# A change to a kernel

A Trainium2 kernel in raw Bass for eight cores. Each change is traced through the code before it is run; then its result is given, and at the end why.

## The inputs

From the reference program:

~~~python
kernel_name = 'mk_adj_preln_d1_adj_r2_3fd27f'
_drawn_inputs = setup_inputs
def setup_inputs(seed: int=0):
    np.random.seed(seed)
    _w = jnp.asarray
    def _rec_inputs():
        import jax
        import jax.numpy as jnp
        _gk = jax.random.key(seed)
        x = -9.29e-06 + 0.01 * jax.random.normal(jax.random.fold_in(_gk, 1), (8192, 128), jnp.float32)
        _a = jax.random.bernoulli(jax.random.fold_in(_gk, 2), 0.000976562, (8192, 8192))
        _af = _a.astype(jnp.float32)
        adj = _af
        return (x, adj)
    x, adj = _rec_inputs()
    def _L0_gnn_setup():
        import jax, jax.numpy as jnp
        import numpy as np
        N = 2048
        IN_C = 128
        OUT_C = 128
        H = 4
        D = OUT_C // H
        C_CURV = 1.0
        EPS = 1e-15
        MAX_TANH_ARG = 1.0 - 1e-05
        NEG_INF = -1e+30
        def logmap0(x, c):
            sqrt_c = jnp.sqrt(c)
            xn = jnp.maximum(jnp.linalg.norm(x, axis=-1, keepdims=True), EPS)
            arg = jnp.minimum(sqrt_c * xn, MAX_TANH_ARG)
            return jnp.arctanh(arg) * x / (sqrt_c * xn)
        def expmap0(v, c):
            sqrt_c = jnp.sqrt(c)
            vn = jnp.maximum(jnp.linalg.norm(v, axis=-1, keepdims=True), EPS)
            return jnp.tanh(sqrt_c * vn) * v / (sqrt_c * vn)
        key = jax.random.key(seed)
        k_x, k_adj, k_w, k_al, k_ar = jax.random.split(key, 5)
        x = 0.01 * jax.random.normal(k_x, (N, IN_C), dtype=jnp.float32)
        adj = (jax.random.uniform(k_adj, (N, N)) < 0.004).astype(jnp.float32)
        lim_w = float(np.sqrt(6.0 / (IN_C + OUT_C)))
        W = jax.random.uniform(k_w, (OUT_C, IN_C), minval=-lim_w, maxval=lim_w, dtype=jnp.float32)
        lim_a = float(np.sqrt(6.0 / (H + D)))
        a_l = jax.random.uniform(k_al, (H, D), minval=-lim_a, maxval=lim_a, dtype=jnp.float32)
        a_r = jax.random.uniform(k_ar, (H, D), minval=-lim_a, maxval=lim_a, dtype=jnp.float32)
        bias = jnp.zeros((OUT_C,), dtype=jnp.float32)
        return {'x': x, 'adj': adj, 'W': W, 'a_l': a_l, 'a_r': a_r, 'bias': bias}
    _L0_gnn_all = _L0_gnn_setup()
    _L0_gnn_in = {k: v for k, v in _L0_gnn_all.items() if k in ('W', 'a_l', 'a_r', 'bias')}
    del _L0_gnn_all
    return {'x': x, 'adj': adj, 'L0_gnn_W': _L0_gnn_in['W'], 'L0_gnn_a_l': _L0_gnn_in['a_l'], 'L0_gnn_a_r': _L0_gnn_in['a_r'], 'L0_gnn_bias': _L0_gnn_in['bias']}
def setup_inputs(seed=0):
    import zlib
    import numpy as np
    out = dict(_drawn_inputs(seed))
    spreads = {'L0_gnn_bias': (0.0, 0.1)}
    factors = {}
    for name, (base, spread) in spreads.items():
        noise = np.random.default_rng([zlib.crc32(name.encode()), seed]).standard_normal(out[name].shape)
        drawn = base * np.exp(spread * noise) if base else spread * noise
        out[name] = jnp.asarray(drawn.astype(out[name].dtype))
    for name, factor in factors.items():
        out[name] = (out[name] * factor).astype(out[name].dtype)
    return out
~~~

## The kernel

This version passes the check below. Parts that the changes do not touch are left out, as marked.

~~~python
from contextlib import ExitStack
import concourse.bass as bass
from concourse import mybir
P = 128
ALU = mybir.AluOpType
ACT = mybir.ActivationFunctionType
AX = mybir.AxisListType.X
F32 = mybir.dt.float32
BF16 = mybir.dt.bfloat16
I32 = mybir.dt.int32
U32 = mybir.dt.uint32
NCORES = 8
HEADS = 4
BITS = 8
SEG = 64
SLOTS = 24
NEAR = 10
LANE = 4
LANES = 3
PEEL = 3
ROUNDS = SLOTS // 8
CHUNK = 1024
ADJ_RING = 12
SIGN_RING = 8
MAX_TANH_ARG = 1.0 - 1e-05
EPS_LN = 1e-05
EPS_NORM = 1e-15
NEG = -1e30
class Steps:
    def __init__(self, eng, sem):
        self.eng, self.sem, self.n = eng, sem, 0
    def done(self, ins):
        self.n += 1
        ins.then_inc(self.sem, 1)
        return self.n
    def wait(self):
        self.eng.wait_ge(self.sem, self.n)
    def step(self, ins):
        self.done(ins)
        self.wait()
def build(nc, x, adj, weights_d, bias, packw_d, posrow_d, onesrow_d, lanerow_d, selfent_d, ltri_d, allones_d, iota_d, out):
    N, D = x.shape
    T = N // P
    OWN = adj.shape[0] // P
    WORDS = N // BITS
    NCH = N // CHUNK
    BPC = CHUNK // WORDS
    CHUNKS = OWN * NCH
    NSEG = WORDS // SEG
    CANDS = NSEG * 8
    HD = D // HEADS
    ROW = D + HEADS
    RW = ROW + HEADS
    HW = ROW + 1
    QUADS = T // 4
    PIECE = 8
    NPIECE = T // PIECE
    RT_RING = 8
    EXPO = 127 * WORDS
    ENTRIES = PEEL * SLOTS
    NEAR_ROUNDS = -(-NEAR // 8)
    REACH = NEAR + LANE * LANES
    AT_EL, AT_ROW, AT_LANE = LANE, LANE + HEADS, LANE + HEADS + 1
    TOLD = AT_LANE + LANES
    PAD = 4.0 * EXPO
    LAST = OWN - 1
    PARTS = ((0, 40), (40, 64))
    GROUPS = ((0, 3), (3, 6), (6, 8))
    MOST = 3
    OUTS = ((0, 6), (6, 8))
    EARLY, LATE = range(len(OUTS))
    ROOTS_AFTER_QUAD, LOGS_AFTER_QUAD = 11, 13
    ACT_RELUS, DVE_RELUS = 2, 1
    EARLY_SIGNS = {8: 0, 10: 1, 12: 2, 13: 3, 14: 4, 15: 5}
    HELD = 20
    RANK_AT, TOLD_AT, TOPS_AT, MAXIMA_AT, DENS_AT = 0, 16, 32, 0, 64
    BATCHES = ((0, 1), (1, 2), (2, 3), (3, 4), (4, 5), (5, 6), (6, 7), (7, 8))
    LANES_IN, ATTEND_IN = (3, 6, None), (5, None, None)
    table = nc.dram_tensor("table", (N, HW), F32, kind="Internal").ap()
    with ExitStack() as ctx:
        def sb(name, shape, dt=F32):
            return ctx.enter_context(nc.sbuf_tensor(name, shape, dt))
        def ps(name, shape, dt=F32):
            return ctx.enter_context(nc.psum_tensor(name, shape, dt))
        def sem(name):
            return ctx.enter_context(nc.semaphore(name))
        weights = sb("weights", [P, 2 * P + 2 * HEADS + RW])
        ident, wraw = weights[:, 0:P], weights[:, P:2 * P]
        ablk, waug = weights[:, 2 * P:2 * P + 2 * HEADS], weights[:, 2 * P + 2 * HEADS:]
        packw = sb("packw", [P, BITS, P], BF16)
# ... lines 91 to 102 left out
        X = sb("X", [P, T, D])
        r_own = sb("r_own", [P, OWN, D])
        H = sb("H", [P, T, HW])
# ... lines 106 to 113 left out
        FIRST = GROUPS[0][1]
        GG = sb("GG", [P, FIRST * NEAR + len(GROUPS) * LANE, HW])
# ... lines 116 to 118 left out
        GX = Xflat[:, OWN * D:OWN * D + (OWN - FIRST) * NEAR * HW].rearrange("p (k r) -> p k r", r=HW)
# ... lines 120 to 147 left out
        ends = r_own
# ... lines 149 to 163 left out
        vsum = sb("vsum", [P, D])
# ... lines 165 to 187 left out
        po = ps("po", [P, 2, 512])
# ... lines 189 to 233 left out
        summed = sem("summed")
        sums_kept = sem("sums_kept")
# ... lines 236 to 271 left out
        def by_head(ap):
            return ap.rearrange("p (h d) -> p h d", h=HEADS)
        def along(ap, n):
            return ap.unsqueeze(2).broadcast_to([ap.shape[0], ap.shape[1], n])
        def rows_of(t):
            return GG[:, t * NEAR:(t + 1) * NEAR, :] if t < FIRST else GX[:, (t - FIRST) * NEAR:(t - FIRST + 1) * NEAR, :]
        def rows_of_group(g):
            t0, t1 = GROUPS[g]
            rows = GG[:, t0 * NEAR:t1 * NEAR, :] if t0 < FIRST else GX[:, (t0 - FIRST) * NEAR:(t1 - FIRST) * NEAR, :]
            return rows.rearrange("p (j k) r -> p j k r", k=NEAR)
        def lane_rows(g):
            return GG[:, FIRST * NEAR + g * LANE:FIRST * NEAR + (g + 1) * LANE, :]
        def r_of(t):
            return r_own[:, t, :] if t < OWN else X[:, t, :]
        def means_of(quad):
            return quad + 1 if quad < 2 else quad // 2 + 2
        def any_flagged(eng):
            eng.wait_ge(any_ready, 1)
            eng.nop(nofuse=True)
            return eng.value_load(anyi[0:1, 0:1], min_val=0, max_val=OWN)
        def po_of(quad):
            return po if quad % 2 == 0 else keys[:, 1, :].rearrange("p (b n) -> p b n", b=2)
        block = ctx.enter_context(nc.Block())
        @block.sync
        def _(sp):
            def load(i):
                sp.dma_start(X[:, i * PIECE:(i + 1) * PIECE, :].rearrange("p t c -> p (t c)"),
                             x_t[:, i * PIECE * D:(i + 1) * PIECE * D]).then_inc(x_landed[i], 16)
            def constants(*pairs):
                for dst, src in pairs:
                    sp.dma_start(dst, src).then_inc(const_landed, 16)
            for i in range(NPIECE):
                load(i)
            constants((packw[:, :, :], packw_d), (posrow[:, :], posrow_d), (onesrow[:, :], onesrow_d))
            for n in range(CHUNKS):
                if n == 4:
                    constants((lanerow[:, :, :, :], lanerow_d), (selfent[:, :], selfent_d), (ltri[:, :], ltri_d),
                              (allones[:, :], allones_d), (iota[:, :], iota_d),
                              (biasb[:, :], bias.unsqueeze(0).broadcast_to([P, D])))
                t, c = divmod(n, NCH)
                if n >= ADJ_RING:
                    sp.wait_ge(signed, n - ADJ_RING + 1)
                if n == HELD:
                    sp.wait_ge(table_stored, 16 * NPIECE)
                sp.dma_start(adjbuf[:, n % ADJ_RING, :], adj[t * P:(t + 1) * P, c * CHUNK:(c + 1) * CHUNK]) \
                    .then_inc(adj_landed[n % ADJ_RING], 16)
            for group, (t0, t1) in enumerate(OUTS):
                sp.wait_ge(out_ready, group + 1)
                sp.dma_start(out_t[:, t0:t1, :], o[:, t0:t1, :]).then_inc(out_stored, 16)
            sp.wait_ge(out_stored, 16 * len(OUTS))
            with sp.If(any_flagged(sp) > 0):
                for t in range(OWN):
                    sp.wait_ge(d_tile, 2 * t + 1)
                    sp.dma_start(d_pen, adj[t * P:(t + 1) * P, :]).then_inc(d_adj, 16)
                    sp.wait_ge(d_tile, 2 * t + 2)
                    sp.dma_start(out[t * P:(t + 1) * P, :], d_z).then_inc(d_stored, 16)
                    sp.wait_ge(d_stored, 16 * t + 16)
                    sp.sem_inc(d_answer, 1)
        @block.gpsimd
        def _(pool):
            nc.gpsimd.memset(GGflat[:, RT_RING * 4 * P:], 0.0).then_inc(rows_finite, 1)
            def relu(quad):
                pool.wait_ge(means_ready, means_of(quad))
                for t in range(4 * quad + ACT_RELUS + DVE_RELUS, 4 * quad + 4):
                    last = nc.gpsimd.tensor_scalar(r_of(t), X[:, t, :], nmean[:, t:t + 1], 0.0, ALU.add, ALU.max)
                last.then_inc(pool_relu_ready, 1)
            def store(part):
                t0, t1 = PARTS[part]
                pool.wait_ge(factors_ready, part + 1)
                for i in range(t0 // PIECE, t1 // PIECE):
                    pool.wait_ge(h_kept, (i + 1) * PIECE // 4)
                    nc.gpsimd.dma_start(table_t[:, i * PIECE * HW:(i + 1) * PIECE * HW],
                                        H[:, i * PIECE:(i + 1) * PIECE, :].rearrange("p t c -> p (t c)")) \
                        .then_inc(table_stored, 16)
            for quad in range(QUADS):
                relu(quad)
            store(0)
            store(1)
            pool.wait_ge(table_stored, 16 * NPIECE)
            pool.wait_ge(rows_finite, 1)
            def fetch(buf, index, done):
                for k in range(index.shape[1]):
                    nc.gpsimd.indirect_dma_start(
                        buf[:, k, :], None, table, bass.IndirectOffsetOnAxis(ap=index[:, k:k + 1], axis=0),
                        bounds_check=N - 1, oob_is_err=False).then_inc(done, 16)
            for g, (t0, t1) in enumerate(GROUPS):
                for t in range(t0, t1):
                    if t == LAST:
                        pool.wait_ge(vlists_ready, g + 1)
                        pool.nop(nofuse=True)
                        fetch(lane_rows(g), vidx[:, g, :], v_gathered[g])
                    pool.wait_ge(lists_ready, t + 1)
                    pool.nop(nofuse=True)
                    fetch(rows_of(t), idx[:, t, :], gathered[t])
                if t1 <= LAST:
                    pool.wait_ge(vlists_ready, g + 1)
                    pool.nop(nofuse=True)
                    fetch(lane_rows(g), vidx[:, g, :], v_gathered[g])
            for t in range(OWN):
                pool.wait_ge(gathered[t], 16 * NEAR)
            for g in range(len(GROUPS)):
                pool.wait_ge(v_gathered[g], 16 * LANE)
        @block.scalar
        def _(act):
            def sign(n):
                act.wait_ge(adj_landed[n % ADJ_RING], 16 * (n // ADJ_RING + 1))
                if n >= SIGN_RING:
                    act.wait_ge(packed, n - SIGN_RING + 1)
                nc.scalar.activation(signs[:, n % SIGN_RING, :], adjbuf[:, n % ADJ_RING, :], ACT.Sign,
                                     bias=neg_tiny[:, :]).then_inc(signed, 1)
            def root_of(part, k, src, ready):
                t0, t1 = PARTS[part]
                act.wait_ge(ready, part + 1)
                nc.scalar.activation(root[:, k, t0:t1], src[:, t0:t1], ACT.Sqrt).then_inc(root_ready, 1)
            loads = [0]
            def preload(func):
                nc.scalar.activation(junk[:, :], ones[:, :], func).then_inc(loaded, 1)
                loads[0] += 1
            def logs(part):
                t0, t1 = PARTS[part]
                act.wait_ge(arg_ready, part + 1)
                nc.scalar.activation(sm[:, 3, t0:t1], sm[:, 1, t0:t1], ACT.Ln, bias=1.0, scale=1.0) \
                    .then_inc(logs_ready, 1)
                nc.scalar.activation(sm[:, 2, t0:t1], sm[:, 1, t0:t1], ACT.Ln, bias=1.0, scale=-1.0) \
                    .then_inc(logs_ready, 1)
            def relu(quad):
                act.wait_ge(means_ready, means_of(quad))
                for t in range(4 * quad, 4 * quad + ACT_RELUS):
                    last = nc.scalar.activation(r_of(t), X[:, t, :], ACT.Relu, bias=nmean[:, t:t + 1])
                last.then_inc(relu_ready, 1)
            def keep_turned(quad):
                act.wait_ge(turned, quad + 1)
                if quad >= RT_RING:
                    act.wait_ge(projected, quad - RT_RING + 1)
                nc.scalar.copy(rTs[:, quad % RT_RING, :], pt[:, quad % 2, :]).then_inc(rT_ready, 1)
            def keep_rows(quad):
                act.wait_ge(projected, quad + 1)
                here = slice(4 * quad, 4 * quad + 4)
                got = po_of(quad)[:, :, 0:2 * RW].rearrange("p b (t c) -> p b t c", t=2)
                if quad < OWN // 4:
                    nc.scalar.copy(own_el[:, here, :].rearrange("p (b t) c -> p b t c", b=2), got[:, :, :, ROW:RW])
                nc.scalar.copy(H[:, here, 0:ROW].rearrange("p (b t) c -> p b t c", b=2), got[:, :, :, 0:ROW]) \
                    .then_inc(h_kept, 1)
# ... lines 415 to 440 left out
            logs(1)
            for n in range(len(EARLY_SIGNS), NCH):
                sign(n)
            def probs(g):
                J = GROUPS[g][1] - GROUPS[g][0]
                act.wait_ge(logits_ready, g + 1)
                nc.scalar.activation(prob[:, 0:J, :, :], lg[:, 0:J, :, :], ACT.Exp).then_inc(probs_ready, 1)
                act.wait_ge(vlogits_ready, g + 1)
                nc.scalar.activation(vprob[:, :, :], vlg[:, :, :], ACT.Exp).then_inc(vprobs_ready, 1)
            for n in range(NCH, CHUNKS):
                sign(n)
                t, c = divmod(n, NCH)
                if t in ATTEND_IN and c == 3:
                    probs(ATTEND_IN.index(t))
            def gates(group):
                t0, t1 = OUTS[group]
                act.wait_ge(o_ready, group + 1)
                nc.scalar.activation(gate[:, t0:t1, :], o[:, t0:t1, :], ACT.Sigmoid).then_inc(gate_ready, 1)
            def norms(group):
                t0, t1 = OUTS[group]
                act.wait_ge(gated, group + 1)
                for t in range(t0, t1):
                    nc.scalar.activation(gate[:, t, :], o[:, t, :], ACT.Square, accum_out=nrm[:, t:t + 1]) \
                        .then_inc(norms_summed, 1)
            def norm_roots(group):
                t0, t1 = OUTS[group]
                act.wait_ge(norms_summed, t1)
                nc.scalar.activation(root8[:, t0:t1], nrm[:, t0:t1], ACT.Sqrt).then_inc(norms_rooted, 1)
            def tanhs(group):
                t0, t1 = OUTS[group]
                act.wait_ge(norms_kept, group + 1)
                nc.scalar.activation(tanh8[:, t0:t1], norm8[:, t0:t1], ACT.Tanh).then_inc(tanh_ready, 1)
            def finish(group):
                gates(group)
                act.wait_ge(loaded, loads[0])
                preload(ACT.Sqrt)
                norms(group)
                norm_roots(group)
                act.wait_ge(loaded, loads[0])
                preload(ACT.Tanh)
                tanhs(group)
# ... lines 482 to 500 left out
        def _(pe):
            def multiply_weights():
                nc.tensor.matmul(po[:, 1, 0:2 * HEADS], wraw, ablk, start=True, stop=True).then_inc(w_turned, 1)
            def pack(n):
                t, c = divmod(n, NCH)
                if c == 0:
                    if t >= 2:
                        pe.wait_ge(keys_read, t - 1)
                    for half in range(WORDS // 512):
                        nc.tensor.matmul(keys[:, t % 2, half * 512:(half + 1) * 512],
                                         onesrow[:, :], posrow[:, half * 512:(half + 1) * 512],
                                         start=True, stop=False)
                pe.wait_ge(signed, n + 1)
                for k in range(BPC):
                    for half in range(WORDS // 512):
                        at = k * WORDS + half * 512
                        last = nc.tensor.matmul(keys[:, t % 2, half * 512:(half + 1) * 512],
                                                packw[:, c * BPC + k, :], signs[:, n % SIGN_RING, at:at + 512],
                                                start=False, stop=(c * BPC + k == BITS - 1))
                last.then_inc(packed, 1)
            def turn(quad):
                pe.wait_ge(relu_ready, quad + 1)
                pe.wait_ge(own_relu_ready, quad + 1)
                pe.wait_ge(pool_relu_ready, quad + 1)
                if quad >= 2:
                    pe.wait_ge(rT_ready, quad - 1)
                for j in range(4):
                    last = nc.tensor.transpose(pt[:, quad % 2, j * P:(j + 1) * P], r_of(quad * 4 + j), ident[:, :])
                last.then_inc(turned, 1)
            def project(quad):
                pe.wait_ge(rT_ready, quad + 1)
                if quad >= 2:
                    pe.wait_ge(h_kept, quad - 1)
                width = RW if quad < OWN // 4 else ROW
                for j in range(4):
                    last = nc.tensor.matmul(po_of(quad)[:, j // 2, j % 2 * RW:j % 2 * RW + width],
                                            rTs[:, quad % RT_RING, j * P:(j + 1) * P], waug[:, 0:width],
                                            start=True, stop=True)
                last.then_inc(projected, 1)
            pe.wait_ge(w_landed, 16)
# ... lines 541 to 543 left out
            for quad in range(QUADS):
                if quad + 1 < QUADS:
                    turn(quad + 1)
                project(quad)
                if quad == min(EARLY_SIGNS):
                    pe.wait_ge(const_landed, 16 * 9)
                if quad in EARLY_SIGNS:
                    pack(EARLY_SIGNS[quad])
            for n in range(len(EARLY_SIGNS), NCH):
                pack(n)
            pe.wait_ge(h_kept, QUADS)
            def sums(t, j, back_j):
                if t >= 2:
                    pe.wait_ge(sums_kept, t - 1)
                pe.wait_ge(weighted, t + 1)
                for k in range(0, NEAR, 4):
                    w = min(4, NEAR - k)
                    nc.tensor.matmul(po[:, t % 2, 0:w * D].rearrange("p (g c) -> p g c", g=w), ident[:, :],
                                     rows_of(t)[:, k:k + w, 0:D], start=(k == 0), stop=False)
                nc.tensor.matmul(po[:, t % 2, 2 * D:3 * D], ident[:, :], selfp[:, j, :], start=False, stop=False)
                nc.tensor.matmul(po[:, t % 2, 3 * D:4 * D], back_j, vsum[:, :], start=False, stop=True) \
                    .then_inc(summed, 1)
            def rank(g):
                n = (GROUPS[g][1] - GROUPS[g][0]) * LANES
                to = pt[:, 1, RANK_AT:RANK_AT + n]
                pe.wait_ge(more_made, g + 1)
                nc.tensor.matmul(to, ltri[:, :], more[:, 0:n], start=True, stop=False)
                for j in range(n - 1):
                    nc.tensor.matmul(to[:, j + 1:n], allones[:, :], more[:, j:j + 1].broadcast_to([P, n - 1 - j]),
                                     start=False, stop=False)
                nc.tensor.matmul(to, allones[:, :], zeros[:, 0:n], start=False, stop=True).then_inc(ranked, 1)
            def tell(g):
                t0, t1 = GROUPS[g]
                pe.wait_ge(placed, g + 1)
                for j in range(t1 - t0):
                    for c in range(LANES):
                        last = nc.tensor.matmul(pt[:, 1, TOLD_AT:TOLD_AT + TOLD], place[:, g % 2, j * LANES + c, :],
                                                far[:, t0 + j, c, :], start=(j == 0 and c == 0),
                                                stop=(t0 + j == t1 - 1 and c == LANES - 1))
                last.then_inc(told_moved, 1)
            def move_maxima(g):
                pe.wait_ge(maxima_ready, g + 1)
                pe.wait_ge(back_placed, g + 1)
                for j in range(GROUPS[g][1] - GROUPS[g][0]):
                    at = MAXIMA_AT + j * LANES * HEADS
                    last = nc.tensor.matmul(pt[:, 0, at:at + LANES * HEADS], back[:, g % 2, j * P:(j + 1) * P],
                                            vmaxima[:, :, :].rearrange("p c h -> p (c h)"), start=True, stop=True)
                last.then_inc(maxima_moved, 1)
            def move_largest(g):
                t0, t1 = GROUPS[g]
                pe.wait_ge(largest_ready, g + 1)
                for j in range(t1 - t0):
                    for c in range(LANES):
                        last = nc.tensor.matmul(pt[:, 1, TOPS_AT:TOPS_AT + HEADS], place[:, g % 2, j * LANES + c, :],
                                                largest[:, t0 + j, :], start=(j == 0 and c == 0),
                                                stop=(t0 + j == t1 - 1 and c == LANES - 1))
                last.then_inc(largest_moved, 1)
            def attend(g):
                t0, t1 = GROUPS[g]
                pe.wait_ge(vsums_ready, g + 1)
                for j in range(t1 - t0):
                    last = nc.tensor.matmul(pt[:, 0, DENS_AT + j * HEADS:DENS_AT + (j + 1) * HEADS],
                                            back[:, g % 2, j * P:(j + 1) * P], vden[:, :], start=True, stop=True)
                last.then_inc(vdens_moved, 1)
                for t in range(t0, t1):
                    sums(t, t - t0, back[:, g % 2, (t - t0) * P:(t - t0 + 1) * P])
            for n in range(NCH, CHUNKS):
                pack(n)
                t, c = divmod(n, NCH)
                if t in LANES_IN and c == 1:
                    rank(LANES_IN.index(t))
                if t in LANES_IN and c == 3:
                    tell(LANES_IN.index(t))
                if t in ATTEND_IN and c == 1:
                    move_maxima(ATTEND_IN.index(t))
                if t in ATTEND_IN and c == 3:
                    move_largest(ATTEND_IN.index(t))
                    attend(ATTEND_IN.index(t))
            rank(2)
            tell(2)
            move_maxima(1)
            move_largest(1)
            attend(1)
            pe.wait_ge(over_ready, 1)
            nc.tensor.matmul(keys[0:1, 0, 512:512 + OWN], ones[:, :], over[:, :], start=True, stop=True) \
                .then_inc(flags_counted, 1)
            move_maxima(2)
            move_largest(2)
            attend(2)
            with pe.If(any_flagged(pe) > 0):
                with pe.Fori(0, OWN):
                    with pe.Fori(0, T):
                        pe.wait_ge(d_block, 1)
                        pe.sem_clear(d_block)
                        for h in range(HEADS):
                            last = nc.tensor.matmul(po[:, 0, h * P:(h + 1) * P],
                                                    d_h[:, D + h:D + h + 1].broadcast_to([P, P]), ident[:, :],
                                                    start=True, stop=True)
                        last.then_inc(d_bcast, 1)
                        pe.wait_ge(d_weights, 1)
                        pe.sem_clear(d_weights)
                        for h in range(HEADS):
                            last = nc.tensor.transpose(pt[:, 0, h * P:(h + 1) * P], d_p[:, h * P:(h + 1) * P],
                                                       ident[:, :])
                        last.then_inc(d_turned, 1)
# ... lines 649 to 655 left out
        def _(dve):
            V = nc.vector
# ... lines 658 to 663 left out
            def keep_weights():
                dve.wait_ge(w_turned, 1)
                V.tensor_copy(waug[:, D:RW], po[:, 1, 0:2 * HEADS]).then_inc(waug_ready, 1)
            def statistics(t0, t1):
                for t in range(t0, t1):
                    st.done(V.bn_stats(bn[:, t, :], X[:, t, :]))
            def means(t0, t1):
                here = slice(t0, t1)
                dve.wait_ge(prep_step, st.n)
                st.step(V.tensor_tensor(nmean[:, here], bn[:, here, 1], bn[:, here, 4], ALU.add))
                V.tensor_scalar(nmean[:, here], nmean[:, here], -0.5, None, ALU.mult).then_inc(means_ready, 1)
            def relu(quad):
                dve.wait_ge(means_ready, means_of(quad))
                for t in range(4 * quad + ACT_RELUS, 4 * quad + ACT_RELUS + DVE_RELUS):
                    last = V.tensor_scalar(r_of(t), X[:, t, :], nmean[:, t:t + 1], 0.0, ALU.add, ALU.max)
                last.then_inc(own_relu_ready, 1)
            def relu_statistics(quad):
                dve.wait_ge(relu_ready, quad + 1)
                dve.wait_ge(own_relu_ready, quad + 1)
                dve.wait_ge(pool_relu_ready, quad + 1)
                for t in range(4 * quad, 4 * quad + 4):
                    st.done(V.bn_stats(rbn[:, t, :], r_of(t)))
            def norms2(part):
                t0, t1 = PARTS[part]
                s = [rbn[:, t0:t1, k] for k in range(6)]
                even, odd, spread = sm[:, 4, t0:t1], sm[:, 5, t0:t1], sm[:, 6, t0:t1]
                dve.wait_ge(prep_step, st.n)
                st.done(V.tensor_tensor(even, s[1], s[1], ALU.mult))
                st.done(V.tensor_tensor(odd, s[4], s[4], ALU.mult))
                st.step(V.tensor_tensor(spread, s[2], s[5], ALU.add))
                st.step(V.tensor_tensor(even, even, odd, ALU.add))
                V.scalar_tensor_tensor(norm2[:, t0:t1], even, D / 2, spread, ALU.mult, ALU.add).then_inc(norm2_ready, 1)
            def factors(part, stage):
# ... lines 697 to 707 left out
                elif stage == 1:
# ... lines 709 to 711 left out
                    st.step(V.tensor_scalar(n, n, EPS_NORM, None, ALU.max))
                    V.tensor_scalar(arg, n, MAX_TANH_ARG, None, ALU.min).then_inc(arg_ready, 1)
                    st.step(V.reciprocal(n, n))
                    st.done(V.tensor_tensor(n, n, sd, ALU.mult))
# ... lines 716 to 729 left out
            def extract(t):
                dve.wait_ge(packed, (t + 1) * NCH)
                dve.nop(nofuse=True)
                for s in range(NSEG):
                    last = V.max(cand[:, t, 8 * s:8 * s + 8], keys[:, t % 2, s * SEG:(s + 1) * SEG])
                last.then_inc(keys_read, 1)
            def topk(dst, src, scratch, first, end):
                for r in range(first, end):
                    if r:
                        dec.step(V.match_replace(scratch, dst[:, 8 * r - 8:8 * r], src if r == 1 else scratch, -1.0))
                    dec.step(V.max(dst[:, 8 * r:8 * r + 8], scratch if r else src))
            def decode(t0, t1):
                step, n = dec.step, t1 - t0
                dve.wait_ge(keys_read, t1)
                for t in range(t0, t1):
                    topk(words[:, t, :], cand[:, t, :], spare[:, t - t0, :], 0, ROUNDS)
                dec.done(V.tensor_scalar(keyi[:, 0:n, :], words[:, t0:t1, :], float(WORDS), None, ALU.mult))
                for r in range(PEEL):
                    left, after = (lefts[:, t0:t1, k * SLOTS:(k + 1) * SLOTS] for k in (r, r + 1))
                    step(V.tensor_scalar(topbit[:, 0:n, :], left.bitcast(I32), 0x7F800000, None, ALU.bitwise_and))
                    if r == 0:
                        dec.done(V.tensor_scalar(posi[:, 0:n, :], keyi[:, 0:n, :], WORDS - 1, None, ALU.bitwise_and))
                    step(V.tensor_tensor(after, left, topbit[:, 0:n, :].bitcast(F32), ALU.subtract))
                step(V.tensor_scalar(bitno[:, 0:n, :], lefts[:, t0:t1, 0:ENTRIES].bitcast(I32), 23,
                                     WORDS.bit_length() - 1, ALU.logical_shift_right, ALU.logical_shift_left))
                step(V.tensor_tensor(ents[:, 0:n, :].rearrange("p n (r s) -> p n r s", r=PEEL),
                                     bitno[:, 0:n, :].rearrange("p n (r s) -> p n r s", r=PEEL),
                                     posi[:, 0:n, :].unsqueeze(2).broadcast_to([P, n, PEEL, SLOTS]), ALU.add))
                for t in range(t0, t1):
                    mine = ents[:, t - t0, :]
                    step(V.scalar_tensor_tensor(mine, mine, selfent[:, t:t + 1], mine, ALU.not_equal, ALU.mult))
                    topk(top[:, t, :], mine, spare[:, t - t0, 0:ENTRIES], 0, NEAR_ROUNDS)
                step(V.tensor_scalar(pads[:, t0:t1, :], top[:, t0:t1, 0:NEAR], EXPO - 0.5, PAD, ALU.is_lt, ALU.mult))
                V.scalar_tensor_tensor(idx[:, t0:t1, :], top[:, t0:t1, 0:NEAR], float(-EXPO), pads[:, t0:t1, :],
                                       ALU.add, ALU.add).then_inc(lists_ready, n)
                for t in range(t0, t1):
                    topk(top[:, t, :], ents[:, t - t0, :], spare[:, t - t0, 0:ENTRIES], NEAR_ROUNDS, ROUNDS)
            def give_lanes(g):
                t0, t1 = GROUPS[g]
                J = t1 - t0
                lists = top[:, t0:t1, NEAR:REACH].rearrange("p j (c s) -> p j c s", s=LANE)
                at = dest[:, 0:J, :].rearrange("p j c -> p (j c)")
                dec.wait()
                V.tensor_scalar(more[:, 0:J * LANES].rearrange("p (j c) -> p j c", c=LANES), lists[:, :, :, 0],
                                EXPO - 0.5, None, ALU.is_gt).then_inc(more_made, 1)
                att.done(V.tensor_scalar(far[:, t0:t1, :, 0:LANE], lists, 1.0 - EXPO, 0.0, ALU.add, ALU.max))
                att.step(V.tensor_scalar(moref[:, 0:J, :], lists[:, :, :, 0], EXPO - 0.5, None, ALU.is_gt))
                att.done(V.tensor_scalar(nolane[:, t0:t1, :], moref[:, 0:J, :], -1.0, -NEG, ALU.add, ALU.mult))
                att.step(V.tensor_scalar(dest[:, 0:J, :], moref[:, 0:J, :], -4.0 * N, 4.0 * N + 1.0, ALU.mult, ALU.add))
                dve.wait_ge(ranked, g + 1)
                att.step(V.tensor_tensor(at, at, pt[:, 1, RANK_AT:RANK_AT + J * LANES], ALU.add))
                V.tensor_tensor(place[:, g % 2, 0:J * LANES, :], iota[:, 0:P].unsqueeze(1).broadcast_to([P, J * LANES, P]),
                                at.unsqueeze(2).broadcast_to([P, J * LANES, P]), ALU.is_equal).then_inc(placed, 1)
                att.done(V.scalar_tensor_tensor(lost[:, t0:t1, :], dest[:, 0:J, :], P + 0.5, moref[:, 0:J, :],
                                                ALU.is_gt, ALU.mult))
                dve.wait_ge(told_moved, g + 1)
                att.step(V.tensor_copy(told[:, g, :], pt[:, 1, TOLD_AT:TOLD_AT + TOLD]))
                att.step(V.tensor_scalar(vpads[:, g, :], told[:, g, 0:LANE], 0.5, PAD, ALU.is_lt, ALU.mult))
                V.scalar_tensor_tensor(vidx[:, g, :], told[:, g, 0:LANE], -1.0, vpads[:, g, :], ALU.add, ALU.add) \
                    .then_inc(vlists_ready, 1)
                V.tensor_scalar(back[:, g % 2, 0:J * P], iota[:, 0:J * P], told[:, g, AT_ROW:AT_ROW + 1], None,
                                ALU.is_equal).then_inc(back_placed, 1)
            def lane_logits(g):
                rows = lane_rows(g)
                dve.wait_ge(v_gathered[g], 16 * LANE)
                att.step(V.tensor_tensor(vlg[:, :, :], rows[:, :, D:ROW], rows[:, :, ROW:HW].broadcast_to([P, LANE, HEADS]),
                                         ALU.mult))
                att.step(V.tensor_tensor(vlg[:, :, :], vlg[:, :, :],
                                         told[:, g, AT_EL:AT_ROW].unsqueeze(1).broadcast_to([P, LANE, HEADS]), ALU.add))
                att.step(V.scalar_tensor_tensor(vlg[:, :, :], vlg[:, :, :], 0.2, vlg[:, :, :], ALU.mult, ALU.max))
                att.step(V.scalar_tensor_tensor(vlg[:, :, :], vpads[:, g, :].unsqueeze(2).broadcast_to([P, LANE, HEADS]),
                                                NEG / PAD, vlg[:, :, :], ALU.mult, ALU.add))
                att.step(V.tensor_reduce(vmax[:, :], vlg[:, :, :].rearrange("p k h -> p h k"), AX, ALU.max))
                V.tensor_tensor(vmaxima[:, :, :], told[:, g, AT_LANE:TOLD].unsqueeze(2).broadcast_to([P, LANES, HEADS]),
                                vmax[:, :].unsqueeze(1).broadcast_to([P, LANES, HEADS]), ALU.mult) \
                    .then_inc(maxima_ready, 1)
            def near_logits(g):
                t0, t1 = GROUPS[g]
                J = t1 - t0
# ... lines 809 to 820 left out
            def all_logits(g):
                t0, t1 = GROUPS[g]
                J = t1 - t0
                L, most = lg[:, 0:J, :, :], largest[:, t0:t1, :]
                dve.wait_ge(maxima_moved, g + 1)
                moved = pt[:, 0, MAXIMA_AT:MAXIMA_AT + J * LANES * HEADS].rearrange("p (j c h) -> p j c h", c=LANES, h=HEADS)
                att.step(V.tensor_tensor(fmax[:, 0:J, :, :], moved,
                                         nolane[:, t0:t1, :].unsqueeze(3).broadcast_to([P, J, LANES, HEADS]), ALU.add))
                att.step(V.tensor_reduce(L[:, :, NEAR + 1, :], fmax[:, 0:J, :, :].rearrange("p j c h -> p j h c"), AX,
                                         ALU.max))
                V.tensor_reduce(most, L.rearrange("p j k h -> p j h k"), AX, ALU.max).then_inc(largest_ready, 1)
                dve.wait_ge(largest_ready, g + 1)
                V.tensor_tensor(L, L, most.unsqueeze(2).broadcast_to([P, J, NEAR + 2, HEADS]), ALU.subtract) \
                    .then_inc(logits_ready, 1)
                dve.wait_ge(largest_moved, g + 1)
                V.tensor_tensor(vlg[:, :, :], vlg[:, :, :],
                                pt[:, 1, TOPS_AT:TOPS_AT + HEADS].unsqueeze(1).broadcast_to([P, LANE, HEADS]),
                                ALU.subtract).then_inc(vlogits_ready, 1)
            def weigh_rows(g):
                t0, t1 = GROUPS[g]
                J = t1 - t0
                rows, pr = rows_of_group(g), prob[:, 0:J, :, :]
                dve.wait_ge(probs_ready, g + 1)
                att.done(V.tensor_reduce(nden[:, t0:t1, :], pr[:, :, 0:NEAR + 1, :].rearrange("p j k h -> p j h k"), AX,
                                         ALU.add))
                att.done(V.tensor_tensor(selfw[:, 0:J, :], pr[:, :, NEAR, :],
                                         H[:, t0:t1, ROW:HW].broadcast_to([P, J, HEADS]), ALU.mult))
                att.step(V.tensor_tensor(pg[:, 0:J, :, :], pr[:, :, 0:NEAR, :],
                                         rows[:, :, :, ROW:HW].broadcast_to([P, J, NEAR, HEADS]), ALU.mult))
                att.step(V.tensor_tensor(selfp[:, 0:J, :].rearrange("p j (h d) -> p j h d", h=HEADS),
                                         H[:, t0:t1, 0:D].rearrange("p j (h d) -> p j h d", h=HEADS),
                                         selfw[:, 0:J, :].unsqueeze(3).broadcast_to([P, J, HEADS, HD]), ALU.mult))
                for t in range(t0, t1):
                    here = rows_of(t)[:, :, 0:D].rearrange("p k (h d) -> p k h d", h=HEADS)
                    V.tensor_tensor(here, here, pg[:, t - t0, :, :].unsqueeze(3).broadcast_to([P, NEAR, HEADS, HD]),
                                    ALU.mult).then_inc(weighted, 1)
            def lane_sums(g):
                rows = lane_rows(g)
                dve.wait_ge(vprobs_ready, g + 1)
                att.done(V.tensor_reduce(vden[:, :], vprob[:, :, :].rearrange("p k h -> p h k"), AX, ALU.add))
                att.step(V.tensor_tensor(vpg[:, :, :], vprob[:, :, :], rows[:, :, ROW:HW].broadcast_to([P, LANE, HEADS]),
                                         ALU.mult))
                here = rows[:, :, 0:D].rearrange("p k (h d) -> p k h d", h=HEADS)
                att.step(V.tensor_tensor(here, here, vpg[:, :, :].unsqueeze(3).broadcast_to([P, LANE, HEADS, HD]), ALU.mult))
                att.step(V.tensor_tensor(rows[:, 0:2, 0:D], rows[:, 0:2, 0:D], rows[:, 2:4, 0:D], ALU.add))
                V.tensor_tensor(vsum[:, :], rows[:, 0, 0:D], rows[:, 1, 0:D], ALU.add).then_inc(vsums_ready, 1)
            def keep_sums(g):
                t0, t1 = GROUPS[g]
                dve.wait_ge(vdens_moved, g + 1)
                att.step(V.tensor_tensor(nden[:, t0:t1, :], nden[:, t0:t1, :],
                                         pt[:, 0, DENS_AT:DENS_AT + (t1 - t0) * HEADS]
                                         .rearrange("p (j h) -> p j h", h=HEADS), ALU.add))
                att.done(V.reciprocal(rden[:, t0:t1, :], nden[:, t0:t1, :]))
                for t in range(t0, t1):
                    dve.wait_ge(summed, t + 1)
                    V.tensor_reduce(ends[:, t, :], po[:, t % 2, :].rearrange("p (g c) -> p c g", g=4), AX, ALU.add) \
                        .then_inc(sums_kept, 1)
            def attend(g):
                lane_logits(g)
                near_logits(g)
                all_logits(g)
                lane_sums(g)
                weigh_rows(g)
                keep_sums(g)
            dve.wait_ge(x_landed[0], 16)
            statistics(0, 4)
            means(0, 4)
            relu(0)
            statistics(4, 8)
            means(4, 8)
            relu(1)
            keep_weights()
            for i in range(1, NPIECE + 1):
                if i < NPIECE:
                    dve.wait_ge(x_landed[i], 16)
                    statistics(i * PIECE, (i + 1) * PIECE)
# ... lines 897 to 908 left out
                if i == NPIECE - 1:
# ... lines 910 to 918 left out
                    st.step(V.tensor_tensor(own_el[:, :, :], own_el[:, :, :], own_factor, ALU.mult))
                    st.done(V.tensor_copy(far[:, :, :, AT_EL:AT_ROW], own_el[:, :, :].unsqueeze(2)
                                          .broadcast_to([P, OWN, LANES, HEADS])))
                    st.done(V.tensor_copy(far[:, :, :, AT_ROW:TOLD], lanerow[:, :, :, :]))
            norms2(1)
            factors(1, 1)
            factors(1, 2)
            for t in range(OWN):
                extract(t)
                for t0, t1 in BATCHES:
                    if t == t1 - 1:
                        decode(t0, t1)
                if t + 1 in LANES_IN:
                    give_lanes(LANES_IN.index(t + 1))
                if t + 1 in ATTEND_IN:
                    attend(ATTEND_IN.index(t + 1))
            step = st.step
            def normed(group):
                t0, t1 = OUTS[group]
                step(V.tensor_tensor(o[:, t0:t1, :].rearrange("p t (h d) -> p (t h) d", h=HEADS),
                                     ends[:, t0:t1, 0:D].rearrange("p t (h d) -> p t h d", h=HEADS),
                                     rden[:, t0:t1, :].unsqueeze(3).broadcast_to([P, t1 - t0, HEADS, HD]), ALU.mult))
            def biased(group):
                t0, t1 = OUTS[group]
                V.tensor_tensor(o[:, t0:t1, :], o[:, t0:t1, :], biasb[:, :].unsqueeze(1).broadcast_to([P, t1 - t0, D]), ALU.add) \
                    .then_inc(o_ready, 1)
            def gates(group):
                t0, t1 = OUTS[group]
                dve.wait_ge(gate_ready, group + 1)
                V.tensor_tensor(o[:, t0:t1, :], o[:, t0:t1, :], gate[:, t0:t1, :], ALU.mult).then_inc(gated, 1)
            def norms(group):
                here = slice(*OUTS[group])
                dve.wait_ge(norms_rooted, group + 1)
                V.tensor_scalar(norm8[:, here], root8[:, here], EPS_NORM, None, ALU.max).then_inc(norms_kept, 1)
                dve.wait_ge(norms_kept, group + 1)
                st.done(V.reciprocal(scale8[:, here], norm8[:, here]))
            def scales(group):
                here = slice(*OUTS[group])
                dve.wait_ge(prep_step, st.n)
                dve.wait_ge(tanh_ready, group + 1)
                V.tensor_tensor(scale8[:, here], scale8[:, here], tanh8[:, here], ALU.mult).then_inc(scales_ready, 1)
            def results(group):
                dve.wait_ge(scales_ready, group + 1)
                for t in range(*OUTS[group]):
                    last = V.scalar_tensor_tensor(o[:, t, :], o[:, t, :], scale8[:, t:t + 1], X[:, t, :],
                                                  ALU.mult, ALU.add)
                last.then_inc(out_ready, 1)
            def finish(group):
                dve.wait_ge(sums_kept, OUTS[group][1])
                dve.wait_ge(att_step, att.n)
                normed(group)
                biased(group)
                gates(group)
                norms(group)
                scales(group)
                results(group)
            give_lanes(2)
            att.wait()
            st.done(V.tensor_reduce(over4[:, :, 0:1], cand[:, :, 7:CANDS:8], AX, ALU.max))
            st.done(V.tensor_copy(over4[:, :, 1:2], words[:, :, SLOTS - 1:SLOTS]))
            st.done(V.tensor_reduce(over4[:, :, 2:3], rest[:, :, :], AX, ALU.max))
            st.done(V.tensor_scalar(over4[:, :, 3:4], top[:, :, REACH:REACH + 1], 1.0 - EXPO, None, ALU.add))
            st.done(V.tensor_reduce(lost1[:, :], lost[:, :, :], AX, ALU.max))
            st.wait()
            step(V.tensor_reduce(over[:, :], over4[:, :, :], AX, ALU.max))
            step(V.tensor_tensor(over[:, :], over[:, :], lost1[:, :], ALU.max))
            V.tensor_scalar(over[:, :], over[:, :], FLAG_AT, None, ALU.is_ge).then_inc(over_ready, 1)
            attend(1)
            dve.wait_ge(flags_counted, 1)
            step(V.tensor_scalar(flagrow[:, :], keys[0:1, 0, 512:512 + OWN], 0.5, None, ALU.is_gt))
            step(V.tensor_reduce(anyflag[:, :], flagrow[:, :], AX, ALU.add))
            V.tensor_copy(anyi[:, :], anyflag[:, :]).then_inc(any_ready, 1)
            finish(EARLY)
            attend(2)
            finish(LATE)
            dve.wait_ge(out_ready, len(OUTS))
            with dve.If(any_flagged(dve) > 0):
                oldmax, newmax, dsum, blocksum, dmax = (d_small[:, k, :] for k in range(5))
                acc = d_acc[:, :].rearrange("p (h d) -> p h d", h=HEADS)
                L = d_l[:, 0:HEADS * P].rearrange("p (h n) -> p h n", h=HEADS)
                probs = d_p[:, 0:HEADS * P].rearrange("p (h n) -> p h n", h=HEADS)
                rescale_log, rescale = d_l[:, HEADS * P:], d_p[:, HEADS * P:]
                def alone(ins):
                    ins.then_inc(d_step, 1)
                    dve.wait_ge(d_step, 1)
                    dve.sem_clear(d_step)
                def answered(signal, value=1):
                    dve.wait_ge(signal, value)
                    dve.sem_clear(signal)
                alone(V.tensor_scalar(d_offdiag, ident[:, :], -1.0, 1.0, ALU.mult, ALU.add))
                with dve.Fori(0, OWN) as t:
                    V.drain().then_inc(d_tile, 1)
# ... lines 1011 to 1048 left out
                    alone(V.tensor_tensor(d_sig, d_z, d_z, ALU.mult))
                    V.tensor_reduce(d_row[:, 0:1], d_sig, AX, ALU.add).then_inc(d_ask[1], 1)
                    answered(d_probs)
                    V.tensor_scalar(d_row[:, 2:3], d_row[:, 1:2], EPS_NORM, None, ALU.max).then_inc(d_ask[2], 1)
                    answered(d_probs)
                    alone(V.reciprocal(d_row[:, 4:5], d_row[:, 2:3]))
# ... lines 1055 to 1059 left out
FLAG_AT = 1.0
def kernel(x, adj, L0_gnn_W, L0_gnn_a_l, L0_gnn_a_r, L0_gnn_bias):
# ... lines 1062 to 1065 left out
    N = 8192
    MINE = N // NCORES
    OWN = MINE // P
    W = N // BITS
# ... lines 1070 to 1103 left out
    args = [nc.dram_tensor(name, a.shape, mybir.dt.from_np(a.dtype), kind="ExternalInput").ap()
            for name, a in feeds[0].items()]
    args.append(nc.dram_tensor("out", (MINE, P), F32, kind="ExternalOutput").ap())
# ... lines 1107 to 1110 left out
~~~

## The check

Each version is built for the chip and then run in the instruction-level simulator with its race detector on. The run must end, and the outputs must be finite and agree with the reference within bounds. A version can fail by a data race, a semaphore race, a deadlock, NaN or inf, wrong values, a read of memory that it has not written, or a refusal by the build. The simulator fills memory that was never written with NaN and refuses most reads of bytes that still belong to an earlier tile.

## Change 1, to the kernel above

~~~diff
--- before.py
+++ after.py
@@ -75,7 +75,8 @@
     HELD = 20
     RANK_AT, TOLD_AT, TOPS_AT, MAXIMA_AT, DENS_AT = 0, 16, 32, 0, 64
     BATCHES = ((0, 1), (1, 2), (2, 3), (3, 4), (4, 5), (5, 6), (6, 7), (7, 8))
-    LANES_IN, ATTEND_IN = (3, 6, None), (5, None, None)
+    LANES_IN, ATTEND_IN = (3, 6, None), (6, None, None)
+    RANK_IN, TELL_IN, MAXIMA_IN, LARGEST_IN = 0, 1, 2, 4
     table = nc.dram_tensor("table", (N, HW), F32, kind="Internal").ap()
     with ExitStack() as ctx:
         def sb(name, shape, dt=F32):
@@ -291,6 +292,8 @@
             return eng.value_load(anyi[0:1, 0:1], min_val=0, max_val=OWN)
         def po_of(quad):
             return po if quad % 2 == 0 else keys[:, 1, :].rearrange("p (b n) -> p b n", b=2)
+        def sums_of(t):
+            return po[:, t % 4 // 2, t % 2 * 2 * D:(t % 2 + 1) * 2 * D]
         block = ctx.enter_context(nc.Block())
         @block.sync
         def _(sp):
@@ -351,6 +354,8 @@
             pool.wait_ge(rows_finite, 1)
             def fetch(buf, index, done):
                 for k in range(index.shape[1]):
+                    if k >= 2:
+                        pool.wait_ge(done, 16 * (k - 1))
                     nc.gpsimd.indirect_dma_start(
                         buf[:, k, :], None, table, bass.IndirectOffsetOnAxis(ap=index[:, k:k + 1], axis=0),
                         bounds_check=N - 1, oob_is_err=False).then_inc(done, 16)
@@ -450,7 +455,7 @@
             for n in range(NCH, CHUNKS):
                 sign(n)
                 t, c = divmod(n, NCH)
-                if t in ATTEND_IN and c == 3:
+                if t in ATTEND_IN and c == LARGEST_IN:
                     probs(ATTEND_IN.index(t))
             def gates(group):
                 t0, t1 = OUTS[group]
@@ -553,16 +558,15 @@
                 pack(n)
             pe.wait_ge(h_kept, QUADS)
             def sums(t, j, back_j):
-                if t >= 2:
-                    pe.wait_ge(sums_kept, t - 1)
+                if t >= 4:
+                    pe.wait_ge(sums_kept, t - 3)
                 pe.wait_ge(weighted, t + 1)
-                for k in range(0, NEAR, 4):
-                    w = min(4, NEAR - k)
-                    nc.tensor.matmul(po[:, t % 2, 0:w * D].rearrange("p (g c) -> p g c", g=w), ident[:, :],
-                                     rows_of(t)[:, k:k + w, 0:D], start=(k == 0), stop=False)
-                nc.tensor.matmul(po[:, t % 2, 2 * D:3 * D], ident[:, :], selfp[:, j, :], start=False, stop=False)
-                nc.tensor.matmul(po[:, t % 2, 3 * D:4 * D], back_j, vsum[:, :], start=False, stop=True) \
-                    .then_inc(summed, 1)
+                to = sums_of(t)
+                for k in range(0, NEAR, 2):
+                    nc.tensor.matmul(to.rearrange("p (g c) -> p g c", g=2), ident[:, :], rows_of(t)[:, k:k + 2, 0:D],
+                                     start=(k == 0), stop=False)
+                nc.tensor.matmul(to[:, 0:D], ident[:, :], selfp[:, j, :], start=False, stop=False)
+                nc.tensor.matmul(to[:, D:2 * D], back_j, vsum[:, :], start=False, stop=True).then_inc(summed, 1)
             def rank(g):
                 n = (GROUPS[g][1] - GROUPS[g][0]) * LANES
                 to = pt[:, 1, RANK_AT:RANK_AT + n]
@@ -610,13 +614,13 @@
             for n in range(NCH, CHUNKS):
                 pack(n)
                 t, c = divmod(n, NCH)
-                if t in LANES_IN and c == 1:
+                if t in LANES_IN and c == RANK_IN:
                     rank(LANES_IN.index(t))
-                if t in LANES_IN and c == 3:
+                if t in LANES_IN and c == TELL_IN:
                     tell(LANES_IN.index(t))
-                if t in ATTEND_IN and c == 1:
+                if t in ATTEND_IN and c == MAXIMA_IN:
                     move_maxima(ATTEND_IN.index(t))
-                if t in ATTEND_IN and c == 3:
+                if t in ATTEND_IN and c == LARGEST_IN:
                     move_largest(ATTEND_IN.index(t))
                     attend(ATTEND_IN.index(t))
             rank(2)
@@ -873,7 +877,7 @@
                 att.done(V.reciprocal(rden[:, t0:t1, :], nden[:, t0:t1, :]))
                 for t in range(t0, t1):
                     dve.wait_ge(summed, t + 1)
-                    V.tensor_reduce(ends[:, t, :], po[:, t % 2, :].rearrange("p (g c) -> p c g", g=4), AX, ALU.add) \
+                    V.tensor_reduce(ends[:, t, :], sums_of(t).rearrange("p (g c) -> p c g", g=2), AX, ALU.add) \
                         .then_inc(sums_kept, 1)
             def attend(g):
                 lane_logits(g)
@@ -881,7 +885,6 @@
                 all_logits(g)
                 lane_sums(g)
                 weigh_rows(g)
-                keep_sums(g)
             dve.wait_ge(x_landed[0], 16)
             statistics(0, 4)
             means(0, 4)
@@ -928,6 +931,8 @@
                 for t0, t1 in BATCHES:
                     if t == t1 - 1:
                         decode(t0, t1)
+                if t in ATTEND_IN:
+                    keep_sums(ATTEND_IN.index(t))
                 if t + 1 in LANES_IN:
                     give_lanes(LANES_IN.index(t + 1))
                 if t + 1 in ATTEND_IN:
@@ -984,12 +989,14 @@
             step(V.tensor_tensor(over[:, :], over[:, :], lost1[:, :], ALU.max))
             V.tensor_scalar(over[:, :], over[:, :], FLAG_AT, None, ALU.is_ge).then_inc(over_ready, 1)
             attend(1)
+            keep_sums(1)
             dve.wait_ge(flags_counted, 1)
             step(V.tensor_scalar(flagrow[:, :], keys[0:1, 0, 512:512 + OWN], 0.5, None, ALU.is_gt))
             step(V.tensor_reduce(anyflag[:, :], flagrow[:, :], AX, ALU.add))
             V.tensor_copy(anyi[:, :], anyflag[:, :]).then_inc(any_ready, 1)
             finish(EARLY)
             attend(2)
+            keep_sums(2)
             finish(LATE)
             dve.wait_ge(out_ready, len(OUTS))
             with dve.If(any_flagged(dve) > 0):
~~~

### Trace

1. The diff, hunk by hunk.
- Constants: `ATTEND_IN` becomes `(6, None, None)`. `RANK_IN, TELL_IN, MAXIMA_IN, LARGEST_IN = 0, 1, 2, 4` are new.
- `sums_of(t)`: a half-bank view of `po`, 256 fp32 columns.
- `fetch`: a Pool wait on `done` before each gather with `k >= 2`. It touches `gathered[t]` and `v_gathered[g]`.
- ACT: `probs` runs at c == 4.
- PE `sums`: the guard becomes `t >= 4` with `sums_kept, t - 3`. Gathered rows go in pairs into `sums_of(t)`.
- PE loop: `rank`, `tell`, `move_maxima` and `move_largest` move to c = 0, 1, 2, 4.
- DVE `keep_sums` reads `sums_of(t)` with g=2. It leaves `attend` and is called at t == 6, after `attend(1)` and after `attend(2)`.

2. Shapes of `sums_of`. D = 128, so each slice is 256 columns. t = 0, 1 use bank 0, t = 2, 3 bank 1, t = 4, 5 bank 0 and t = 6, 7 bank 1. NEAR = 10, so k = 0, 2, 4, 6, 8 gives five pairs. Even rows land in the low 128 columns and odd rows in the high 128. `selfp` is added low and the lane sum high. The reduction over g=2 adds the halves, giving the same total of ten rows, self and lane. `start=(k == 0)` covers all 256 columns, so nothing stale is added. The arithmetic closes.

3. Does the `start` of t = 1 damage t = 0 in the same bank? The Trainium skill's PSUM page says `first_mm` clears bits over the bank and leaves the data. The group of t = 0 has ended by then and needs no further accumulation. Its value survives.

4. Progress at t = 2 and 3. DVE `give_lanes(0)` runs after `extract(2)` and waits for `ranked` 1. PE reaches `rank(0)` at n = 24, after `pack(24)`, which needs `keys_read` 2 and `signed` 25. `extract(2)` needs `packed` 24, already met. `tell(0)` at n = 25 waits for `placed` 1, which DVE raises once it has read the rank. No cycle here.

5. Progress at t = 5 and 6. After `extract(5)` (`packed` 48), DVE runs `give_lanes(1)` and then `attend(0)`. PE ranks at n = 48 and tells at n = 49. `move_maxima(0)` at n = 50 waits for `maxima_ready` 1 from `lane_logits(0)`. `move_largest(0)` at n = 52 waits for `largest_ready` 1. ACT issues `sign(52)` before `probs(0)`, so `pack(52)` can pass. DVE's `attend(0)` ends without needing `summed`. `extract(6)` waits for `packed` 56, and PE gets there after its own `attend(0)`, which needs `weighted` 1 to 3 and `vsums_ready` 1. All of these are produced before `extract(6)`. No deadlock.

6. Buffers kept alive by the later `keep_sums(0)`. `vsum`, `vden`, `selfp` and `back` slot 0 are next written by `give_lanes(2)` or `attend(1)`. Both follow `keep_sums(0)`, which waits for `vdens_moved` 1 and `summed` 3. `pt[:, 1]` for TOPS is written after `largest_ready`, when DVE has already copied `told` for g = 1. The DENS columns in `pt[:, 0]` are read before `move_maxima(1)` can start. These close.

7. Bank sharing in group 0: can DVE read bank 0 while PE writes it? `keep_sums(0)` follows `extract(6)`, which waited for `packed` 56. `pack(55)` comes after sums 0 to 2 in the PE stream, and matmuls complete in program order. The group is therefore finished when DVE reads.

8. Bank sharing in group 1, t = 3, 4, 5. DVE issues all three `weighted` increments in `weigh_rows(1)` and goes directly to `keep_sums(1)`. For t = 4 it waits for `summed` 5 and then reads bank 0, columns 0:256. PE's sums(5) needs `sums_kept` 2, long met because `keep_sums(0)` gave 3, and `weighted` 6, also met. It writes bank 0, columns 256:512, straight after raising `summed` 5. Nothing orders the DVE read of t = 4 against the PE writes of t = 5. The PSUM page says two engines on one bank and quadrant collide even at disjoint columns. The old code put adjacent t in different banks. Group 2 repeats this with t = 6 and 7 in bank 1. This is a real bank conflict, and it comes late, after all CHUNKS.

9. The new Pool wait. `fetch` issues gathers k = 0 and k = 1, each `.then_inc(done, 16)`, with no wait between. At k = 2 it runs `pool.wait_ge(done, 16 * (k - 1))`, so it waits for 16 with two DMAs in flight on one semaphore. At k = 3 it waits for 32 while gathers 1 and 2 may both be in flight, with 48 as the total if both land. At k = 9 it waits for 128 with up to two outstanding. Which increments meet the value 16?

10. The Trainium skill's DMA page says each engine posts its own +1 and that two DMAs in flight on one semaphore can fill each other's count. So 16 may be made of gather 0 alone, gather 1 alone or a mixture. It also says data writes of one queue may finish out of order. No other wait in `fetch` orders gather 0 before gather 1. This is exactly a wait that different increments can meet.

11. Does harmless use rescue it? The wait is only a pace. The readers take the full counts `16 * LANE` and the total for `gathered[t]` at Pool's end (the consumer in `near_logits` is left out). The data is therefore not endangered by this wait, yet the semaphore value is still ambiguous. Elsewhere the printed code never waits for part of such a count. `table_stored` is waited at `16 * NPIECE`, `const_landed` at `16 * 9` even though `packw` is among the first three, and `adj_landed` uses one semaphore per ring slot with a single DMA in flight.

12. Time order of the two faults. The first gather is `fetch(rows_of(0), ...)`, after `lists_ready` 1, and its k = 2 wait comes at once. The bank conflict of step 8 comes only in `attend(1)`, after all 64 chunks are packed. Both faults are present on every schedule in program order.

13. Weighing. The arithmetic, the progress and the buffer lifetimes hold. Two faults stand: the shared-semaphore partial wait in `fetch`, met first, and the unordered PE write and DVE read in one PSUM bank for t = 4 and 5. If same-queue gathers were accepted as completing in order, the second would be the failure. The forecast is a semaphore race at the k = 2 wait, with the bank conflict as the runner-up.

Verdict before the run: it fails with a semaphore race (chance of passing: 8 in 100).

### Result

The version failed with a semaphore race.

~~~text
SemaphoreRace: Pool (I-318) waits for semaphore $148 gathered0 >= 16, which can be met by Pool (I-312) (incremented it to 16) and also by Pool (I-315) (incremented it to 32): on hardware the wait may pass after either.
~~~

## Trying a fix

Steps 9 and 10 found it: Pool I-318 is the k = 2 wait on gathered0 for 16, and I-312 and I-315 are gathers 0 and 1. A repair must count every issued gather at each wait; waiting in pairs does so for `gathered` and `v_gathered`.

~~~diff
--- before.py
+++ after.py
@@ -355,6 +355,6 @@
             def fetch(buf, index, done):
                 for k in range(index.shape[1]):
-                    if k >= 2:
-                        pool.wait_ge(done, 16 * (k - 1))
+                    if k >= 2 and k % 2 == 0:
+                        pool.wait_ge(done, 16 * k)
                     nc.gpsimd.indirect_dma_start(
                         buf[:, k, :], None, table, bass.IndirectOffsetOnAxis(ap=index[:, k:k + 1], axis=0),
~~~

At k = 2, 4, 6 and 8 the wait needs 16 * k, the total of all gathers issued, so neither order is ambiguous. Later increments are ordered after the wait, and at most two gathers stay in flight. Lane fetches wait once, for 32. The waits need only issued DMAs, so no deadlock is added. The main risk is step 8: PE and DVE in one `po` bank, at disjoint columns, if the check tracks banks. Chance of passing: 77 in 100.

The patched version failed with a data race.

~~~text
PsumBankConflict: PSUM bank conflict (core 0): DVE READ(po) and the earlier PE WRITE(po) both use PSUM bank 4, partitions 0-31, and nothing orders them: the earlier instruction is PE instruction #396 and engine DVE is only synchronized with PE instructions through #389. Two engines may not access one 2048-byte PSUM bank within the same 32-partition quadrant at the same time, reads included and whether or not their bytes overlap (here partitions 0-127 on PE and 0-127 on DVE): the bank is one single-ported RAM per partition and the hardware does not arbitrate. On trn2 the NEFF runs to completion and NRT reports TRAINIUM_NC_ERROR_TYPE_PSUM_COLLISION (NRT_EXEC_COMPLETED_WITH_ERR, code 1004), a colliding read can return corrupted data and a colliding Activation or DVE write is mostly dropped; measured for every pairing of a PE write, an Activation read or write and a DVE read or write in one block, clean across quadrants and across banks. Order the two with a semaphore wait, or put them on different banks. (neuron-cc's scheduler fences such pairs, in a pass concourse does not run; Tile se
~~~

### A second try, on top of the first

The first fault is gone: no semaphore race is reported, and the bank conflict of step 8, which it hid, now shows. The numbers fit it: each `sums` issues seven matmuls, so PE #389, the last that DVE is ordered after, would end `sums(4)` and PE #396 `sums(5)`. `keep_sums` waits for `summed` 5 and reads `po` bank 0 for t = 4, while `sums(5)`, needing only `sums_kept` 2, writes the other half of that bank. The lines `t % 4 // 2` and `sums_kept, t - 3` bring this about; t = 6 and 7 repeat it. One cure gives consecutive tiles different banks and makes a tile wait for the read of t - 2 once group 0 is past. Waiting inside group 0 would deadlock, since its reads follow `packed` 56; three half-banks hold it without a wait.

~~~diff
--- before.py
+++ after.py
@@ -294,5 +294,5 @@
             return po if quad % 2 == 0 else keys[:, 1, :].rearrange("p (b n) -> p b n", b=2)
         def sums_of(t):
-            return po[:, t % 4 // 2, t % 2 * 2 * D:(t % 2 + 1) * 2 * D]
+            return po[:, t % 2, t // 2 % 2 * 2 * D:(t // 2 % 2 + 1) * 2 * D]
         block = ctx.enter_context(nc.Block())
         @block.sync
@@ -559,6 +559,6 @@
             pe.wait_ge(h_kept, QUADS)
             def sums(t, j, back_j):
-                if t >= 4:
-                    pe.wait_ge(sums_kept, t - 3)
+                if t >= FIRST:
+                    pe.wait_ge(sums_kept, t - 1)
                 pe.wait_ge(weighted, t + 1)
                 to = sums_of(t)
~~~

Banks now alternate, and from t = 3 on PE waits until t - 2 has been read, so no DVE read meets a PE write in its bank. Tiles 0 and 2 share bank 0 in separate halves, both finished before `keep_sums(0)`. Each new wait is met by a read that needs only earlier sums: t = 3 by `keep_sums(0)`, t = 5 by the read of t = 3. What remains is a conflict in left-out lines. Chance of passing: 86 in 100.

The patched version passed the check.

The run confirms both cures together; neither was tested alone against a pass, and the patched version was not run on a chip. "At most two gathers stay in flight" holds within one `fetch` call: the last pair of one list may overlap the first pair of the next. The first try said that a repair must count every issued gather at each wait. That is too strict: with one semaphore for even k and one for odd k, each wait would count only the gathers issued on its own semaphore, and the sliding window could stay. The patch gives up that window and some lead of PE over DVE. Only t = 5 needs its new wait; elsewhere `weighted` already follows those reads.

## Why change 1 failed

A wait on a shared count is safe only if each increment left out of it is ordered after the wait or after the increments that it counts; the Trainium skill's DMA page supports this, since a second DMA in flight can fill the first one's count. Before the change, `fetch` had no partial wait. A chip would likely not be harmed by this one: it only paces, each gather writes its own `buf[:, k, :]`, and the printed DVE reader waits for `16 * LANE`; the `gathered` reader in `near_logits` is not printed.

The second fault has another rule, from its message and the skill's PSUM page: two engines need an order between their accesses to one bank and quadrant, even at disjoint bytes. Before the change adjacent tiles had different banks, and `sums_kept, t - 1` held PE back until the bank's previous tile had been read.

The trace in hindsight. Steps 9 and 10 decided the first result, step 12 placed it ahead of the bank conflict, and step 8 predicted what the second run showed, for t = 4 and 5.

Step 11 leaned on the left-out `near_logits` for the `gathered` reader, and said so. The first result settles that an ambiguous pacing wait on a shared count is rejected even where the printed code shows no data that it guards.

By the code the conflict also stood for t = 7 against t = 6 in bank 1, though the run stopped before it. The patched version puts those two in different banks. Group 0 needed no wait there, since `keep_sums(0)` starts only after its sums are finished.

To carry over. When a wait is added to throttle DMAs that share one completion semaphore, compare the awaited value with the total already issued at that point; if more has been issued than the value asks for, and no earlier wait has ordered those DMAs, the wait is ambiguous even when it guards no data. When a PSUM layout is repacked, check by bank and quadrant, not by bytes, that every two accesses by different engines are ordered, reads included.
